# A change to a kernel

A Trainium2 kernel in Tile. Each change is traced through the code before it is run; then its result is given, and at the end why.

## The inputs

The reference program's inputs, by name, type and shape:

~~~text
x: float32 [12500, 128]
src: int32 [212500]
dst: int32 [212500]
edge_weight: float32 [212500]
L0_gnn_W1: float32 [128, 64]
L0_gnn_a_src1: float32 [64]
L0_gnn_a_dst1: float32 [64]
L0_gnn_b1: float32 [64]
L0_gnn_W2: float32 [64, 128]
L0_gnn_a_src2: float32 [128]
L0_gnn_a_dst2: float32 [128]
L0_gnn_b2: float32 [128]
L1_gnn_Wq: float32 [128, 128]
L1_gnn_bq: float32 [128]
L1_gnn_Wk: float32 [128, 128]
L1_gnn_bk: float32 [128]
L1_gnn_Wv: float32 [128, 128]
L1_gnn_bv: float32 [128]
L1_gnn_Wskip: float32 [128, 128]
L1_gnn_bskip: float32 [128]
L1_gnn_Wo: float32 [128, 128]
L1_gnn_bo: float32 [128]
L1_gnn_g1: float32 [128]
L1_gnn_b1: float32 [128]
L1_gnn_Wf1: float32 [128, 512]
L1_gnn_bf1: float32 [512]
L1_gnn_Wf2: float32 [512, 128]
L1_gnn_bf2: float32 [128]
L1_gnn_g2: float32 [128]
L1_gnn_b2: float32 [128]
L2_gnn_Wm: float32 [257, 128]
L2_gnn_bm: float32 [128]
L2_gnn_W1: float32 [256, 128]
L2_gnn_b1: float32 [128]
L2_gnn_W2: float32 [128, 128]
L2_gnn_b2: float32 [128]
~~~

## The kernel

This version passes the check below. Parts that the changes do not touch are left out, as marked.

~~~python
from contextlib import ExitStack
import concourse.bass as bass
import concourse.tile as tile
from concourse import mybir
from concourse.bass import ds
from concourse.masks import make_identity
from concourse._compat import with_exitstack
F32 = mybir.dt.float32
I32 = mybir.dt.int32
BF16 = mybir.dt.bfloat16
F8 = mybir.dt.float8e4
AF = mybir.ActivationFunctionType
# ... lines 13 to 18 left out
P = 128
T = (N + P - 1) // P
NP = T * P
LAST = N - (T - 1) * P
D = 128
HID = 64
H = 8
HD = D // H
FF = 512
CH = (E + P - 1) // P
U = 17
GS = 3
NG = (U + GS - 1) // GS
WB, WF = 3, 3
VW = U + WB + WF
EW = VW * P
RC = (CH + P - 1) // P
CP = RC * P
# ... lines 37 to 43 left out
GT = 7
XB = 7
XW = D + H
HV = HD + 1
BIG = 1.0e30
FAR = 255.0
LN_EPS = 1e-5
SM_EPS = 1e-16
@with_exitstack
def gnn_kernel(ctx, tc, a, out):
    nc = tc.nc
    V, S, GP, PE, SY = nc.vector, nc.scalar, nc.gpsimd, nc.tensor, nc.sync
    PSUM = bass.MemoryType.PSUM
    dram = ctx.enter_context(tc.tile_pool(name="dram", bufs=1, space=bass.MemoryType.DRAM))
    const = ctx.enter_context(tc.tile_pool(name="const", bufs=1))
    psp = tc.tile_pool(name="ps", bufs=2, space=PSUM)
    ps_now = psp.__enter__(), {"mm": 2, "b": 2, "t": 2, "h": 2}
    src_e = dram.tile([EP, 1], F32, name="src_e")
    ew_e = dram.tile([EP, 1], F32, name="ew_e")
    dst_e = dram.tile([EP, 1], F32, name="dst_e")
    firsts_d = dram.tile([NB, 1], F32, name="firsts_d")
    list_d = dram.tile([T, 1], I32, name="list_d")
    gen_d = dram.tile([NP, XW], F32, name="gen_d")
    nf_d = dram.tile([5, P], BF16, name="nf_d")
    ww_d = dram.tile([3, D], BF16, name="ww_d")
    feat_d = dram.tile([T, 5, EW], BF16, name="feat_d")
    last_d = dram.tile([T, 5, EW], BF16, name="last_d")
    ewf_d = dram.tile([3, CP * P], BF16, name="ewf_d")
    first_d = dram.tile([1, (CP + 16) * P], BF16, name="first_d")
    xd = dram.tile([NP, D], F32, name="xd")
    x2d = dram.tile([NP, 2 * D], F32, name="x2d")
    st_d = dram.tile([T, P, VW * P], F8, name="st_d")
    se_d = dram.tile([T, P, VW * P], F8, name="se_d")
    t1 = dram.tile([NP, HID + 2], F32, name="t1")
    t2 = dram.tile([NP, D + 2], F32, name="t2")
    tq = dram.tile([NP, 3 * D], BF16, name="tq")
    tkv = dram.tile([NP, D + XW], F32, name="tkv")
    ts_ = dram.tile([NP, D], F32, name="ts_")
    th = dram.tile([NP, D + 1], F32, name="th")
    ident = const.tile([P, P], F32, name="ident")
    make_identity(nc, ident)
    ones = const.tile([P, P], F32, name="ones")
# ... lines 86 to 89 left out
    GP.iota(jslot_i, pattern=[[1, K]], base=0, channel_multiplier=0)
# ... lines 91 to 93 left out
    GP.iota(nid_i, pattern=[[P, T]], base=0, channel_multiplier=1)
# ... lines 95 to 105 left out
    NOV = const.tile([1, 1], I32, name="NOV")
# ... lines 107 to 109 left out
    def psum(shape, tag, name):
        pool, banks = ps_now
        return pool.tile(shape, F32, tag=tag, name=name, bufs=banks[tag])
    def load(name, shape, src):
        w = const.tile(shape, F32, name="w_" + name)
        SY.dma_start(w, src)
        return w
    def mat(name):
        return load(name, list(a[name].shape), a[name])
# ... lines 119 to 122 left out
    def row(name):
        n = a[name].shape[0]
        return load(name, [P, n], a[name].partition_broadcast(P))
    w1x = const.tile([P, HID + 2], F32, name="w1x")
    w2x = const.tile([HID, D + 2], F32, name="w2x")
    avs = {}
    for wx, cols, n in ((w1x, HID, "1"), (w2x, D, "2")):
        S.dma_start(wx[:, :cols], a["L0_gnn_W" + n])
        avs[n] = const.tile([cols, 2], F32, name="av" + n)
        for i, c in enumerate(("src", "dst")):
            S.dma_start(avs[n][:, i:i + 1],
                        a[f"L0_gnn_a_{c}{n}"].rearrange("(p o) -> p o", o=1))
    work = ctx.enter_context(tc.tile_pool(name="work", bufs=2))
    epool = tc.tile_pool(name="edges", bufs=1)
    ep = epool.__enter__()
    rd_ = ep.tile([T, EW + 2], F32, name="raw_d")
    dd = ep.tile([P, RC * P + 1], F32, name="dd")
    sd = ep.tile([P, RC * P], F32, name="sd")
    ed_ = ep.tile([P, RC * P], F32, name="ed_")
    def rows_of(out, src, step, at, n):
        m = out.shape[1]
        lo = -(-max(0, -at) // step)
# ... lines 145 to 162 stand in the diff
    GP.iota(rd_i[0:1, :k], pattern=[[1, k]], base=-k, channel_multiplier=0)
    k = E - (U * P * (T - 1) - WB * P - 1)
    GP.iota(rd_i[96:, k:], pattern=[[1, EW + 2 - k]], base=4 * NP, channel_multiplier=0)
    GP.memset(dd_i[0:1, 0:1], -1)
    k = E - (P - 1) * RC * P
# ... lines 168 to 177 stand in the diff
        x = xp.tile([P, GT, D], F32, name="x_in", bufs=XB)
        n = min(GT, T - 1 - t0)
        SY.dma_start(x[:, :n, :],
                     a["x"][t0 * P:(t0 + n) * P, :].rearrange("(t p) c -> p t c", p=P))
        if n < GT:
            V.memset(x[:, n, :], 0.0)
            SY.dma_start(x[:LAST, n, :], a["x"][(T - 1) * P:N, :])
        return x
    def three(pool, x, shape, name):
        parts = []
        for i in range(3):
            b = pool.tile(shape, BF16, name=f"{name}b{i}")
            S.copy(b, x)
            parts.append(b)
            if i < 2:
                V.tensor_tensor(x, x, b, ALU.subtract)
        return parts
    def square(pool, x, shape, name):
# ... lines 196 to 198 left out
        hi = pool.tile(shape, BF16, name=name + "hi")
        S.copy(hi, i)
        yield
        lo = pool.tile(shape, BF16, name=name + "lo")
        V.tensor_tensor(lo, i, hi, ALU.subtract)
        yield
        return hi, lo
    blocks = dst_e[0:E, :].rearrange("(b w) o -> b (w o)", w=W)
    def lower(pool, first, target, n, name):
        j1 = pool.tile([n, NB], F32, name=name + "j1")
        nblk = pool.tile([n, 1], F32, name=name + "nb")
        V.tensor_scalar(j1, first[:n, :], target, None, op0=ALU.is_lt, op1=ALU.add,
                        accum_out=nblk)
        blk = pool.tile([n, 1], F32, name=name + "bk")
        V.tensor_scalar(blk, nblk, -1.0, 0.0, op0=ALU.add, op1=ALU.max)
# ... lines 214 to 216 left out
        GP.indirect_dma_start(out=db, out_offset=None, in_=blocks,
# ... lines 218 to 220 left out
        V.tensor_scalar(j2, db, target, None, op0=ALU.is_lt, op1=ALU.add, accum_out=within)
        r = pool.tile([n, 1], F32, name=name + "rw")
        V.scalar_tensor_tensor(r, blk, float(W), within, op0=ALU.mult, op1=ALU.add)
# ... lines 224 to 229 left out
    def chunks(out, x, on):
        o = out.rearrange("p (r b) -> p r b", b=RC)
        for b0 in range(0, RC, 4):
            n = min(4, RC - b0)
# ... lines 234 to 238 left out
    def small_rows(rp):
        ni_ = rp.tile([1, P], I32, name="ni_")
        GP.iota(ni_, pattern=[[1, P]], base=0, channel_multiplier=0)
# ... lines 242 to 245 left out
        hi, lo = yield from square(rp, n_, [1, P], "n2")
        o1 = rp.tile([1, P], BF16, name="o1")
        V.memset(o1, 1.0)
        for k, x in enumerate((hi, lo, m2, o1, o1)):
            SY.dma_start(nf_d[k:k + 1, :], x)
        SY.dma_start(NF, nf_d)
    def weight_rows(pool):
        n = RC * P // 4
# ... lines 254 to 277 left out
    def in_order(wp):
        V.tensor_copy(dd, dd_i)
        yield
        falls = wp.tile([P, RC * P], BF16, name="falls")
        nf = wp.tile([P, 1], F32, name="nf")
        V.scalar_tensor_tensor(falls, dd[:, 1:], 0.0, dd[:, :RC * P], op0=ALU.add, op1=ALU.is_lt,
                               accum_out=nf)
        yield
        V.tensor_copy(sd, sd_i)
# ... lines 287 to 289 left out
        V.tensor_copy(rd_, rd_i)
        V.tensor_scalar_min(unsorted, pf[:1, :1], 1.0)
        yield
        pad_i = wp.tile([1, EP - CP * P], I32, name="pad_i")
        GP.iota(pad_i, pattern=[[1, EP - CP * P]], base=5 * NP, channel_multiplier=0)
        pad = wp.tile([1, EP - CP * P], F32, name="pad")
        V.tensor_copy(pad, pad_i)
        zero = wp.tile([1, EP - CP * P], F32, name="zero")
        GP.memset(zero, 0.0)
        for d, x, y in ((dst_e, dd[:, 1:], pad), (src_e, sd, zero), (ew_e, ed_, zero)):
            SY.dma_start(flat(d), x)
            SY.dma_start(d[CP * P:EP, :].rearrange("(p f) o -> p (f o)", p=1), y)
            yield
    def from_lists():
        k = WB * P + 1
        SY.dma_start(rd_[0:1, k:], dst_e[0:EW + 2 - k, :].rearrange("(p f) o -> p (f o)", p=1))
        at1 = dst_e[U * P - k:U * P - k + 1, :]
        SY.dma_start(rd_[1:, :], bass.AP(at1.tensor, at1.offset, [[U * P, T - 1], [1, EW + 2]]))
        SY.dma_start(sd, flat(src_e))
        SY.dma_start(dd[0:1, 1:], dst_e[0:RC * P, :].rearrange("(p f) o -> p (f o)", p=1))
        before = dst_e[RC * P - 1:RC * P, :]
        SY.dma_start(dd[1:, :], bass.AP(before.tensor, before.offset,
                                        [[RC * P, P - 1], [1, RC * P + 1]]))
    def fixed(wp):
        zb = wp.tile([1, 15 * P], BF16, name="zb")
        GP.memset(zb, 0.0)
        SY.dma_start(first_d[:, 0:P], zb[:, :P])
        SY.dma_start(first_d[:, (CP + 1) * P:], zb)
        none = wp.tile([1, T], I32, name="none")
        GP.memset(none, 0)
# ... lines 320 to 336 stand in the diff
        tid = wp.tile([T, 1], I32, name="tid")
        GP.iota(tid, pattern=[[0, 1]], base=0, channel_multiplier=1)
        tn = wp.tile([P, 1], F32, name="tn")
        V.tensor_copy(tn, tn_i)
        tn1 = wp.tile([P, 1], F32, name="tn1")
        V.tensor_scalar_mul(tn1, tn, -1.0)
        tn2 = wp.tile([P, 1], F32, name="tn2")
        V.tensor_scalar_add(tn2, tn, float(P))
        yield
        w = rd_[:, 1:EW + 1]
        eq = wp.tile([T, EW - P], BF16, name="eq")
        long_ = wp.tile([T, 1], F32, name="long_")
        V.scalar_tensor_tensor(eq, w[:, P:], 0.0, w[:, :EW - P], op0=ALU.add, op1=ALU.is_equal,
                               accum_out=long_)
        yield
        f = wp.tile([T, 2], F32, name="f")
# ... lines 353 to 360 left out
        flag = wp.tile([1, T], F32, name="flag")
        V.tensor_copy(flag, p2[:1, :T])
        zr = wp.tile([1, T], F32, name="zr")
        V.memset(zr, 0.0)
        ord_ = wp.tile([1, T], F32, name="ord_")
        V.tensor_tensor_scan(ord_, flag, zr, 0.0, op0=ALU.add, op1=ALU.add)
        V.tensor_copy(NOV, ord_[:, T - 1:T])
        at = wp.tile([1, T], F32, name="at")
        V.scalar_tensor_tensor(at, flag, -float(2 * T), ord_, op0=ALU.mult, op1=ALU.add)
# ... lines 370 to 377 left out
        at_i = wp.tile([T, 1], I32, name="at_i")
        V.tensor_copy(at_i, p3[:T, 0:1])
        GP.indirect_dma_start(out=list_d, in_=tid, in_offset=None,
# ... lines 381 to 384 left out
        yield from chunks(IDX, sd, V.tensor_copy)
        ch = wp.tile([P, RC * P], F32, name="ch")
        V.tensor_tensor(ch, dd[:, 1:], dd[:, :RC * P], ALU.not_equal)
        yield
        yield from chunks(FIRST, ch, S.copy)
        m = wp.tile([P, RC * P], BF16, name="m")
# ... lines 391 to 394 left out
        V.tensor_scalar(dl, w, tn1[:T, :], FAR, op0=ALU.add, op1=ALU.min)
        V.tensor_scalar_max(dl, dl, -1.0)
        yield
        xb = wp.tile([T, EW], BF16, name="xb")
        S.copy(xb, dl)
        SY.dma_start(feat_d[:, 2, :], xb)
        hi, lo = yield from square(wp, dl, [T, EW], "q")
        for k, y in ((3, hi), (4, lo)):
# ... lines 403 to 405 left out
    def before_gat1(dp, t0, x):
        at = slice(t0, t0 + GT)
        st = dp.tile([P, GT, V.BN_STATS_DIM], F32, name="st")
        for j in range(GT):
            V.bn_stats(st[:, j, :], x[:, j, :])
        yield
        mv = dp.tile([P, GT, V.BN_AGGR_DIM], F32, name="mv")
        for j in range(GT):
# ... lines 414 to 421 left out
        pm = psum([P, 512], "h", "pm")[:, :GT * (HID + 2)].rearrange("p (t c) -> p t c", t=GT)
        for j0, n in ((0, 4), (4, GT - 4)):
            h = dp.tile([P, 4, D], F32, name="h")
            for j in range(n):
                t = t0 + j0 + j
# ... lines 427 to 439 left out
        r = dp.tile([P, GT, HID + 2], F32, name="r")
        V.memset(r[:, :, HID:HID + 1], 1.0)
        S.copy(r[:, :, :HID], pm[:, :, :HID])
        V.tensor_copy(AM[:, at, :], pm[:, :, HID:])
        yield
        V.tensor_copy(r[:, :, HID + 1:], AM[:, at, 0:1])
        SY.dma_start(t1[t0 * P:(t0 + GT) * P, :].rearrange("(t p) c -> p t c", p=P), r)
# ... lines 447 to 451 left out
        V.scalar_tensor_tensor(MX, e0, 0.2, e0, op0=ALU.mult, op1=ALU.max)
# ... lines 453 to 456 left out
            V.tensor_copy(ADX[:, :, i, :], am)
            if i < 2:
                V.tensor_tensor(am, am, ADX[:, :, i, :], ALU.subtract)
    def run(gens, every, also):
        gens, live, more, turn = iter(gens), [], True, 0
        while more or live or also:
            if more and turn % every == 0:
                g = next(gens, None)
                more = g is not None
                if more:
                    live.append(g)
            live = [g for g in live if next(g, live) is not live]
            also = [g for g in also if next(g, also) is not also]
            turn += 1
    unsorted = const.tile([1, 1], I32, name="unsorted")
# ... lines 472 to 478 stand in the diff
        SY.dma_start(wqkv[:, i * D:(i + 1) * D], a["L1_gnn_W" + c])
        SY.dma_start(brow[:, i * D:(i + 1) * D], line(a["L1_gnn_b" + c]))
    b01, b02 = row("L0_gnn_b1"), row("L0_gnn_b2")
    wskip, wo = mat("L1_gnn_Wskip"), mat("L1_gnn_Wo")
    wf1 = mat("L1_gnn_Wf1")
    wf2 = load("wf2", [P, FF // P, D], a["L1_gnn_Wf2"].rearrange("(k p) c -> p k c", p=P))
    bskip = col("L1_gnn_bskip")
    bf1 = load("bf1", [P, FF // P], a["L1_gnn_bf1"].rearrange("(k p) -> p k", p=P))
    bo = load("bo", [1, D], line(a["L1_gnn_bo"]))
    SY.dma_start(brow[:, 4 * D:], line(a["L1_gnn_bf2"]))
    g1, bn1, g2, bn2 = col("L1_gnn_g1"), col("L1_gnn_b1"), row("L1_gnn_g2"), row("L1_gnn_b2")
    wres = const.tile([P, D], F32, name="wres")
    wd = load("wd", [P, D], a["L2_gnn_Wm"][0:D, :])
    ws = load("ws", [P, D], a["L2_gnn_Wm"][D:2 * D, :])
    bm = row("L2_gnn_bm")
# ... lines 494 to 499 left out
    with tc.tile_pool(name="prepared", bufs=1) as wp, tc.tile_pool(name="before", bufs=3) as dp:
        def fold(wx, rows_, cols, n):
# ... lines 502 to 504 left out
            wt = wp.tile([cols, rows_], F32, name="wt" + n)
# ... lines 506 to 512 left out
        def folds():
            for _ in range(40):
                yield
            yield from fold(w2x, HID, D, "2")
# ... lines 517 to 521 left out
            wt = wp.tile([P, D], F32, name="wst")
# ... lines 523 to 527 left out
            V.tensor_add(wres, pv, ident)
            pv = psum([P, P], "mm", "pv")
            PE.matmul(pv[:1, :], bskip, wo, start=True, stop=True)
            yield
            V.tensor_add(brow[:, 3 * D:4 * D], pv[:1, :], bo)
            yield
        for _ in fold(w1x, P, HID, "1"):
            pass
        def others():
            for _ in range(4):
                yield
            yield from in_order(wp)
            yield from prepared(wp)
        def tiles():
            for i in range(T // GT):
                if 2 <= i < T // GT - XB + 2:
# ... lines 544 to 551 stand in the diff
        with tc.tile_pool(name="prep", bufs=1) as pp:
            n_over = nc.values_load(NOV[0:1, 0:1], min_val=0, max_val=T)
            with tc.For_i(0, n_over) as i:
                t = nc.values_load(LIST[0:1, ds(i, 1)], min_val=0, max_val=T - 1)
                db = pp.tile([SP_, SF], F32, name="db")
                SY.dma_start(db, dst_e[0:E, :].rearrange("(p f) o -> p (f o)", p=SP_))
                fb = pp.tile([SP_, SF // W], F32, name="fb")
                V.tensor_copy(fb, db.rearrange("p (b w) -> p b w", w=W)[:, :, 0])
                SY.dma_start(firsts_d.rearrange("(p b) o -> p (b o)", p=SP_), fb)
                first = pp.tile([P, NB], F32, name="first")
                SY.dma_start(first, firsts_d.rearrange("b o -> (b o)").partition_broadcast(P))
                tg = pp.tile([P, 1], F32, name="tg")
                V.tensor_copy(tg, nid[:, ds(t, 1)])
                r0 = lower(pp, first, tg, P, "pa")
                tg1 = pp.tile([P, 1], F32, name="tg1")
                V.tensor_scalar_add(tg1, tg, 1.0)
# ... lines 568 to 570 left out
                V.tensor_copy(ROWG[:, ds(t, 1)], r0)
                V.tensor_copy(DEGG[:, ds(t, 1)], dg)
# ... lines 573 to 578 left out
                V.tensor_scalar(NCH[0:1, ds(i, 1)], mxi, K.bit_length() - 1, None,
                                op0=ALU.arith_shift_right)
    def w_(shape, name, bufs=None):
        return work.tile(shape, F32, name=name, bufs=bufs)
    def norm(src, rs, nm):
        st = w_([P, V.BN_STATS_DIM], "st")
        V.bn_stats(st, src)
# ... lines 586 to 595 left out
        S.activation(h, x, AF.Relu, bias=NM[:, t:t + 1], scale=RS[:, t:t + 1])
        return h
    def pre(t, x):
        yield from norm(x, RS[:, t:t + 1], NM[:, t:t + 1])
# ... lines 600 to 602 left out
    def features(src, t, c=D):
        x = w_([P, c], "x", 4)
        if src is not a["x"] or t < T - 1:
            SY.dma_start(x, src[rows(t), :])
        else:
            V.memset(x, 0.0)
            SY.dma_start(x[:LAST, :], src[t * P:N, :])
        return x
    def transposed(src, cols=D):
        pt = psum([P, 512], "mm", "pt")
        PE.transpose(pt[:cols, :P], src, ident)
        yield
        o = w_([P, P], "tp", bufs=4)
# ... lines 616 to 627 left out
    def rows(t):
        return slice(t * P, (t + 1) * P)
    def gat_begin(t, hT, wx, c, table):
# ... lines 631 to 637 left out
        SY.dma_start(table[rows(t), :], r[:, :c + 2])
# ... lines 639 to 650 left out
    def gat_end(r, c, bias):
# ... lines 652 to 655 left out
        V.scalar_tensor_tensor(o[:, :c], r[:, :c], z, bias, op0=ALU.mult, op1=ALU.add)
        return o[:, :c]
    def after_gat1(t, r, x):
        o = gat_end(r, HID, b01)
        S.activation(o, o, AF.Relu)
        yield
        oT = yield from transposed(o, HID)
        yield from gat_begin(t, oT, w2x, D, t2)
    def after_gat2(t, r, x):
# ... lines 665 to 668 left out
        SY.dma_start(x2d[rows(t), :], xx)
        yield
        hT = yield from transposed((yield from pre(t, xx[:, :D])))
# ... lines 672 to 678 left out
        r = w_([P, D + XW], "kv")
# ... lines 680 to 683 left out
        SY.dma_start(tkv[rows(t), :], r)
# ... lines 685 to 690 left out
        SY.dma_start(tq[rows(t), :], q3)
    def after_attn(t, r, x):
# ... lines 693 to 714 left out
        yield from norm(po, rs, nm)
        y = w_([P, D], "y")
        S.activation(y, po, AF.Identity, bias=nm, scale=rs)
# ... lines 718 to 739 left out
        yield from norm(p2, rs2, nm2)
        u = w_([P, D], "u")
        S.activation(u, p2, AF.Identity, bias=nm2, scale=rs2)
# ... lines 743 to 745 left out
        SY.dma_start(xd[rows(t), :], u)
        hT = yield from transposed((yield from pre(t, u)))
# ... lines 748 to 752 left out
        SY.dma_start(ts_[rows(t), :], r)
    def after_max(t, r, x):
        yield
        hT = yield from transposed(act_norm(t, x))
# ... lines 757 to 762 left out
        has = w_([P, 1], "has")
# ... lines 764 to 766 left out
        gT = yield from transposed(g)
# ... lines 768 to 780 left out
        SY.dma_start(xd[rows(t), :], x)
        yield
        yield from norm(x, RS[:, t:t + 1], NM[:, t:t + 1])
# ... lines 784 to 786 left out
        SY.dma_start(th[rows(t), :], h3)
    def after_sum(t, r, x):
# ... lines 789 to 793 left out
        V.scalar_tensor_tensor(o, r[:, :D], z, x, op0=ALU.mult, op1=ALU.add)
# ... lines 795 to 799 left out
    def listed(table, c, begin, chunk, wid, ew=False, dt=F32):
        with tc.tile_pool(name="loop", bufs=1) as lp, tc.tile_pool(name="edge", bufs=1) as ed:
            acc = lp.tile([P, XW], F32, name="l_acc")
# ... lines 803 to 811 left out
            res = lp.tile([P, XW], F32, name="l_res")
            st = {"acc": acc, "m": m, "s": s, "ad": adt, "q": qt, "q3": q3, "h": hr, "deg": deg, "ed": ed,
                  "res": res}
            n_over = nc.values_load(NOV[0:1, 0:1], min_val=0, max_val=T)
            with tc.For_i(0, n_over) as i:
                t = nc.values_load(LIST[0:1, ds(i, 1)], min_val=0, max_val=T - 1)
                n = nc.values_load(NCH[0:1, ds(i, 1)], min_val=0, max_val=E // K + 1)
                end = begin(t, st)
                V.tensor_copy(at, ROWG[:, ds(t, 1)])
                V.tensor_copy(deg, DEGG[:, ds(t, 1)])
                V.tensor_copy(rem, deg)
                with tc.For_i(0, n):
                    pos = lp.tile([P, K], F32, name="l_pos")
                    V.tensor_scalar(pos, jslot, at, float(E - 1), op0=ALU.add, op1=ALU.min)
                    pos_i = lp.tile([P, K], I32, name="l_pos_i")
                    V.tensor_copy(pos_i, pos)
                    def fetch(src, name):
                        f = lp.tile([P, K], F32, name=name)
                        for j in range(K):
                            GP.indirect_dma_start(
                                out=f[:, j:j + 1], out_offset=None, in_=src,
                                in_offset=bass.IndirectOffsetOnAxis(ap=pos_i[:, j:j + 1], axis=0))
                        return f
                    idf = fetch(src_e, "l_idf")
                    idx = lp.tile([P, K], I32, name="l_idx")
                    V.tensor_copy(idx, idf)
                    if ew:
                        st["ew"] = fetch(ew_e, "l_ew")
                    g = ed.tile([P, K, c], dt, name="l_g")
                    for j in range(K):
                        GP.indirect_dma_start(
                            out=g[:, j, :], out_offset=None, in_=table,
                            in_offset=bass.IndirectOffsetOnAxis(ap=idx[:, j:j + 1], axis=0))
                    mk = ed.tile([P, K], F32, name="mk")
                    V.tensor_scalar(mk, jslot, rem, None, op0=ALU.is_lt)
                    ng = ed.tile([P, K], F32, name="ng")
                    V.tensor_scalar(ng, mk, BIG, -BIG, op0=ALU.mult, op1=ALU.add)
                    chunk(g, mk, ng, st)
                    V.tensor_scalar_add(at, at, float(K))
                    V.tensor_scalar_add(rem, rem, -float(K))
                end()
                SY.dma_start(gen_d[ds(t * P, P), :wid], res[:, :wid])
    def gat_listed(table, c):
        def begin(t, st):
            h, m, s, acc, ad, res = (st[k] for k in ("h", "m", "s", "acc", "ad", "res"))
            SY.dma_start(h[:, :c + 2], table[ds(t * P, P), :])
            V.tensor_copy(ad, AD[:, ds(t, 1)])
            V.tensor_copy(acc[:, :c], h[:, :c])
            V.memset(s[:, 0:1], 1.0)
            V.tensor_copy(m[:, 0:1], MX[:, ds(t, 1)])
            def end():
                V.tensor_copy(res[:, :c], acc[:, :c])
                V.tensor_copy(res[:, c:c + 1], s[:, 0:1])
            return end
        def chunk(g, mk, ng, st):
            m, s, acc, ad, ed = (st["m"][:, 0:1], st["s"][:, 0:1], st["acc"][:, :c], st["ad"],
                                 st["ed"])
            e = ed.tile([P, K], F32, name="e")
            V.tensor_scalar(e, g[:, :, c + 1], ad, None, op0=ALU.add)
            V.scalar_tensor_tensor(e, e, 0.2, e, op0=ALU.mult, op1=ALU.max)
            V.tensor_add(e, e, ng)
# ... lines 873 to 884 left out
            V.scalar_tensor_tensor(s, s, corr, cs, op0=ALU.mult, op1=ALU.add)
# ... lines 886 to 889 left out
            V.scalar_tensor_tensor(acc, acc, corr, red[:, :c], op0=ALU.mult, op1=ALU.add)
        listed(table, c + 2, begin, chunk, c + 1)
    def attn_listed():
        def begin(t, st):
            SY.dma_start(st["q3"], tq[ds(t * P, P), :])
# ... lines 895 to 897 left out
            def end():
                V.tensor_copy(st["res"], st["acc"])
            return end
        def chunk(g, mk, ng, st):
# ... lines 902 to 920 left out
            red = ed.tile([P, XW], F32, name="redh")
# ... lines 922 to 925 left out
        listed(tkv, D + XW, begin, chunk, XW)
    def plain_listed(table, c, init, ew, chunk):
        def begin(t, st):
            V.memset(st["acc"], init)
            def end():
                V.tensor_copy(st["res"][:, :D], st["acc"][:, :D])
                V.tensor_copy(st["res"][:, D:D + 1], st["deg"])
# ... lines 933 to 936 left out
    def max_chunk(g, mk, ng, st):
        acc, ew, ed = st["acc"][:, :D], st["ew"], st["ed"]
        for j in range(K):
            V.scalar_tensor_tensor(g[:, j, :], st["ww"], ew[:, j:j + 1], g[:, j, :],
                                   op0=ALU.mult, op1=ALU.add)
# ... lines 942 to 958 left out
    def one_hot(out, pm):
        S.activation(out, pm[:, :out.shape[1], :], AF.Relu, scale=-1.0, bias=ones[:, 0:1],
# ... lines 961 to 971 left out
    RG = 4
    RU = RG * NG
    def last_rows(pool):
        tn_i = pool.tile([T, 1], I32, name="tn_i", bufs=1)
        V.tensor_scalar(tn_i, nid_i[:T, 0:1], -P, None, op0=ALU.mult)
        tn1 = pool.tile([T, 1], F32, name="tn1", bufs=1)
# ... lines 978 to 980 left out
        o1 = pool.tile([T, n], BF16, name="lo1", bufs=1)
        V.memset(o1, 1.0)
        for c0 in range(0, EW, n):
            n = min(n, EW - c0)
            rd_ = pool.tile([T, 4 * P + 1], F32, name="lrd")
            k = max(0, WB * P - c0)
            if k:
                V.memset(rd_[0:1, :k], -1.0)
            if k < n + 1:
                e0 = c0 + k - WB * P
                SY.dma_start(rd_[0:1, k:n + 1],
                             dst_e[e0:e0 + n + 1 - k, :].rearrange("(p f) o -> p (f o)", p=1))
            at1 = dst_e[(U - WB) * P + c0:(U - WB) * P + c0 + 1, :]
# ... lines 994 to 997 left out
            lst = pool.tile([T, 4 * P], F32, name="lst")[:, :n]
            V.tensor_tensor(lst, rd_[:, 1:n + 1], rd_[:, :n], ALU.not_equal)
            yield
            dl = pool.tile([T, 4 * P], F32, name="ldl")[:, :n]
            V.tensor_scalar(dl, rd_[:, :n], tn1, FAR, op0=ALU.add, op1=ALU.min)
            yield
            V.tensor_scalar(dl, dl, -1.0, -FAR, op0=ALU.max, op1=ALU.add)
            yield
            V.tensor_tensor(dl, dl, lst, ALU.mult)
            yield
            V.tensor_scalar_add(dl, dl, FAR)
            yield
            xb = pool.tile([T, 4 * P], BF16, name="lxb")[:, :n]
            S.copy(xb, dl)
            hi, lo = yield from square(pool, dl, [T, n], f"lq{n}")
            for k, y in enumerate((o1[:, :n], o1[:, :n], xb, hi, lo)):
                SY.dma_start(last_d[:, k, c0:c0 + n], y)
            yield
    class Pass:
        feats, bufs = feat_d, 18
        chain_at, e2_at, tile_at = None, None, None
        tail, e2_last = (0, 0, 0), None
        banks = {}
        source, width = None, D
        made, whole = True, True
        def __init__(self):
            self.rhs, self.gs, self.f, self.fa, self.x, self.n0 = {}, {}, {}, {}, {}, {}
            self.st, self.se, self.acc = {}, {}, {}
        def load(self, u):
            yield
        def load2(self, u):
            yield
        def x_load(self, t):
            if self.source is not None:
                self.x[t] = features(self.source, t, self.width)
            yield
        def gather(self, u, i):
            c, n = groups_of(u)[i]
            g = self.pool.tile([P, GS, self.wid], self.dt, name="g", bufs=self.bufs)
            for j in range(n):
                k = u * U + c + j
                GP.indirect_dma_start(
# ... lines 1040 to 1057 left out
        def batches(self, t):
            ws = [w for w in range(VW) if 0 <= t * U + w - WB < CH]
            return [ws[i:i + 4] for i in range(0, len(ws), 4)]
        def batch(self, t, b, n):
# ... lines 1062 to 1066 left out
            if self.whole:
                se = self.pool.tile([P, 4, P], F32, name="sef", bufs=3)[:, :len(ws), :]
# ... lines 1069 to 1074 left out
            yield
            if not self.whole:
                se = self.se[t][:, at, :]
            if self.made:
                S.copy(se, self.se[t][:, at, :])
            else:
                one_hot(se, pm)
            if not self.whole and b == n - 1:
                SY.dma_start(se_d[t], self.se[t].rearrange("p w n -> p (w n)"))
            yield
            for j, w in enumerate(ws):
                x, i = self.rhs[t * U + w - WB]
                m = x.shape[2]
                PE.matmul(acc[:, :m], se[:, j, :], x[:, i, :], start=(b == 0 and j == 0),
                          stop=(b == n - 1 and j == len(ws) - 1))
            yield
        def ends(self, t, post):
            acc = self.acc.pop(t)
            gt = self.pool.tile([P, XW], F32, name="gt")
            SY.dma_start(gt[:, :self.wids], gen_d[rows(t), :self.wids])
            self.gt = gt
            r = yield from self.result(t, acc)
            yield
            yield from post(t, r, self.x.pop(t, None))
        def listed_too(self, t, r):
            w = self.wids
            V.copy_predicated(r[:, :w], FLAG[:, t:t + 1].to_broadcast([P, w]), self.gt[:, :w])
        def summed(self, acc, w):
            r = self.pool.tile([P, XW], F32, name="r")
            if self.whole:
                S.copy(r[:, :w], acc[:, :w])
                yield
            else:
                r3 = self.pool.tile([P, 2, XW], F32, name="r3")
                S.copy(r3[:, :, :w], acc[:, w:3 * w].rearrange("p (i c) -> p i c", i=2))
                yield
                V.tensor_add(r[:, :w], acc[:, :w], r3[:, 0, :w])
                V.tensor_add(r[:, :w], r[:, :w], r3[:, 1, :w])
            return r
    def edge_pass(name, table, wid, dt, wids, work_of, post, extra=()):
        nonlocal ps_now
        w = work_of
        with tc.tile_pool(name=name, bufs=2) as pool, \
                tc.tile_pool(name="ps_" + name, bufs=1, space=PSUM) as pp, tc.manual_schedule():
            ps_now, w.pool, w.table, w.wid, w.dt, w.wids = (pp, w.banks), pool, table, wid, dt, wids
            cal = {}
            def at(r, rank, g):
                cal.setdefault(r, []).append((rank, g))
            for u in range(T):
                r0 = u * RU
                at(r0 - RU, 0, w.load(u))
                at(r0 + RU - 4 - w.tail[0] * (u == T - 1), 0, w.load2(u))
                for i, _ in enumerate(groups_of(u)):
                    at(r0 - RU + i * RG, 0, w.gather(u, i))
                    at(r0 + i * RG, 5, w.e1(u, i))
                    if w.e2_at is not None:
                        e2_at = w.e2_at if u < T - 2 else w.e2_last or w.e2_at
                        at(r0 + e2_at[i] - w.tail[0] * (u == T - 1), 4, w.e2(u, i))
                if w.chain_at is not None:
                    at(r0 + w.chain_at - w.tail[0] * (u == T - 1), 3, w.chain(u))
                n = len(w.batches(u))
                rt = r0 + w.tile_at
                loads = rt - RU
                rt -= w.tail[1] * (u == T - 2) + w.tail[2] * (u == T - 1)
                at(min(loads, rt + RU - 9 - 3 * (n - 1) - 2), 0, w.tile_load(u))
                at(rt, 0, w.x_load(u))
                for b in range(n):
                    at(rt + RU - 9 - 3 * (n - 1 - b), 2, w.batch(u, b, n))
                at(rt + RU - 4, 1, w.ends(u, post))
            for g in extra:
                at(0, 1, g(pool))
            live, r = [], min(cal)
            while live or cal:
                live += cal.pop(r, [])
                live.sort(key=lambda g: g[0])
                live = [g for g in live if next(g[1], live) is not live]
                r += 1
    def nodes_of(pool, u):
        f = pool.tile([5, EW], BF16, name="fe", bufs=2)
        SY.dma_start(f[:, :U * P], feat_d[u, :, WB * P:(WB + U) * P])
        if u > 0:
            SY.dma_start(f[:, U * P:(U + WF) * P], feat_d[u - 1, :, (WB + U) * P:])
        if u + 1 < T:
            SY.dma_start(f[:, (U + WF) * P:], feat_d[u + 1, :, :WB * P])
        return f
    def spread(u, f, sts, c, n, each):
        todo = [(u, c, c, n)]
        if u > 0 and c < WF:
            todo.append((u - 1, c, U + c, min(n, WF - c)))
        lo = max(c, U - WB)
        if u + 1 < T and lo < c + n:
            todo.append((u + 1, lo, U + WF + lo - (U - WB), c + n - lo))
        pm = {}
        lag = 0 if f is None else 2
        for i in range(len(todo) + lag):
# ... lines 1170 to 1174 left out
            if lag and 1 <= i <= len(todo):
                _, _, at, m = todo[i - 1]
# ... lines 1177 to 1188 left out
    def logits(pool, k, h, u):
        g = -(-U // k)
        lg = pool.tile([P, k, g + 2, h], F32, name="lg", bufs=4)
# ... lines 1192 to 1206 left out
    def node_max(pool, lg, n0, k, h, pb):
# ... lines 1208 to 1211 left out
        def forward():
            s0, n, lt = todo
            V.tensor_tensor_scan(fw[:, s0 * P:(s0 + n) * P], n0[:, s0 * P:(s0 + n) * P],
                                 lt[:r, :n, :].rearrange("p j e -> p (j e)"),
                                 fw[:, s0 * P - 1:s0 * P] if s0 else 0.0,
                                 op0=ALU.add, op1=ALU.max)
# ... lines 1218 to 1231 left out
        V.tensor_tensor_scan(bw[:, ::-1], n0[:, P + 1:w + 1][:, ::-1], fw[:, P:][:, ::-1], 0.0,
                             op0=ALU.add, op1=ALU.max)
# ... lines 1234 to 1247 left out
    class gat(Pass):
        chain_at, e2_at, tile_at = RU + 5, range(RU + 13, 2 * RU + 1, 2), 2 * RU
        def __init__(self, c, source=None):
# ... lines 1251 to 1256 left out
            self.lg, self.am, self.p, self.lo, self.hs = {}, {}, {}, {}, {}
# ... lines 1258 to 1267 left out
        def e1(self, u, i):
# ... lines 1269 to 1283 left out
            yield from spread(u, self.f[u], self.st[u], c0, n, each)
            S.copy(lg[:, 0, 1 + c0:1 + c0 + n, :], self.gs[u, i][:, :n, c + 1:c + 2])
            if c0 + n - 1 == last:
                if not self.made:
                    SY.dma_start(st_d[u], self.st[u].rearrange("p w n -> p (w n)"))
                am = self.am[u] = pool.tile([P, U, 2], F32, name="am", bufs=3)
                n = last + 1
                V.tensor_reduce(am[:, :n, :],
                                ex[:, :6 * n].rearrange("p (c s v) -> p c v s", s=3, v=2),
                                AX.X, ALU.add)
            yield
        def chain(self, u):
# ... lines 1296 to 1301 left out
            pb = yield from node_max(pool, lg, self.n0[u], 1, 1, ps_)
            ml = pool.tile([P, 2, U], F32, name="ml")
            V.tensor_tensor(ml[:, 0, :n], am[:, :n, 0], pb[:, 0, :n, 0], ALU.add)
            V.tensor_tensor(ml[:, 1, :n], am[:, :n, 0], lg[:, 0, 1:1 + n, 0], ALU.add)
# ... lines 1306 to 1314 left out
            lo = self.lo[u] = pool.tile([P, U, 2], F32, name="lo")
            fi = FIRST[:, u * U:u * U + n]
            V.tensor_mul(lo[:, :n, 0], p[:, 1, :n], fi)
            S.copy(lo[:, :n, 1], fi)
            yield
        def e2(self, u, i):
            pool, c, w = self.pool, self.c, self.w
            c0, m = groups_of(u)[i]
            if self.whole:
                xs = pool.tile([P, GS, w], F32, name="xf", bufs=14)
# ... lines 1325 to 1329 left out
            if self.whole:
                S.copy(x[:, :, c + 1:], self.lo[u][:, c0:c0 + m, :])
            else:
                yield
                S.copy(x[:, :, c + 1:], self.lo[u][:, c0:c0 + m, :])
                xs = pool.tile([P, GS, 3 * w], BF16, name="xs", bufs=12)
                yield from split_in_place(xs[:, :m, :], x, w)
# ... lines 1337 to 1339 left out
        def tile_load(self, t):
            yield from super().tile_load(t)
            hs = self.hs[t] = self.pool.tile([P, self.c + 2], F32, name="hs_", bufs=3)
            SY.dma_start(hs, self.table[rows(t), :])
            yield
        def result(self, t, acc):
            pool, c, w = self.pool, self.c, self.w
            r = yield from self.summed(acc, w)
# ... lines 1348 to 1350 left out
            V.scalar_tensor_tensor(r[:, :c + 1], self.hs[t][:, :c + 1], corr, r[:, :c + 1],
                                   op0=ALU.mult, op1=ALU.add)
            self.listed_too(t, r)
            return r
    class attn(Pass):
        bufs, source, width = 17, x2d, 2 * D
        chain_at, tile_at = RU + 7, 2 * RU + 2
        e2_at = [RU + 15 + r for r in (0, 2, 4, 6, 7, 11)]
        tail, e2_last = (11, 12, 29), range(RU + 15, RU + 21)
# ... lines 1360 to 1363 left out
        def load(self, u):
            self.st[u] = self.node_hots(u)
            for t in (u, u + 1):
                if t < T and t not in self.q:
                    self.q[t] = self.pool.tile([P, 3 * D], BF16, name="q", bufs=5)
                    SY.dma_start(self.q[t], tq[rows(t), :])
# ... lines 1370 to 1373 left out
        def e1(self, u, i):
# ... lines 1375 to 1380 left out
            def each(k, t, st, first, stop):
                if first:
                    qe.append(by4("qe", "qe"))
# ... lines 1384 to 1386 left out
            yield from spread(u, None, self.st[u], c0, n, each)
# ... lines 1388 to 1391 left out
        def chain(self, u):
# ... lines 1393 to 1397 left out
            pb = yield from node_max(pool, lg, self.n0[u], 3, H, ps_)
# ... lines 1399 to 1404 left out
        def e2(self, u, i):
# ... lines 1406 to 1409 left out
            xs = pool.tile([P, GS, XW], F32, name="xf", bufs=14)
# ... lines 1411 to 1414 left out
        def result(self, t, acc):
            r = yield from self.summed(acc, XW)
            self.listed_too(t, r)
            return r
    class maximum(Pass):
        feats, bufs, source, made = last_d, 20, xd, False
# ... lines 1421 to 1425 left out
        def load(self, u):
            pool = self.pool
            e0, n = u * U * P, chunks_of(u) * P
            w = self.w[u] = pool.tile([9, U * P], BF16, name="w", bufs=3)
            for i in range(3):
                SY.dma_start(w[3 * i:3 * i + 3, :n], ewf_d[:, e0:e0 + n])
            n0 = self.n0[u] = pool.tile([P, U * P], BF16, name="n0", bufs=3)
            SY.dma_start(n0[:, :n], first_d[0, P + e0:P + e0 + n].partition_broadcast(P))
            yield
        def e1(self, u, i):
# ... lines 1436 to 1445 left out
            fm = pool.tile([P, GS, P], F32, name="fm", bufs=4)
            V.tensor_tensor_scan(fm[:, :m, :].rearrange("p j e -> p (j e)"), self.n0[u][:, cols],
                                 pg, self.prev, op0=ALU.add, op1=ALU.max)
# ... lines 1449 to 1454 left out
            ft = pool.tile([P, GS, D + 1], F32, name="xf", bufs=12)
# ... lines 1456 to 1460 left out
        def result(self, t, acc):
            r = yield from self.summed(acc, D + 1)
            self.listed_too(t, r)
            return r
    class total(maximum):
        bufs, made = 24, True
# ... lines 1467 to 1473 left out
                self.rhs[u * U + c0 + j] = self.gs[u, i], j
            yield
    some_r = nc.values_load(some[0:1, 0:1], min_val=0, max_val=T + 1)
    with tc.If(some_r > 0):
        unsorted_r = nc.values_load(unsorted[0:1, 0:1], min_val=0, max_val=1)
        with tc.If(unsorted_r > 0):
            sort_edges(tc, a, dram, psum, ident, None, src_e, ew_e, dst_e)
            from_lists()
            with tc.tile_pool(name="again", bufs=1) as wp:
                none = wp.tile([1, T], I32, name="none_")
                V.memset(none, 0)
                SY.dma_start(list_d.rearrange("(p t) c -> p (t c)", p=1), none)
                for _ in prepared(wp):
                    pass
        places()
        gat_listed(t1, HID)
    epool.__exit__(None, None, None)
    psp.__exit__(None, None, None)
    edge_pass("gat1", t1, HID + 2, F32, HID + 1, gat(HID), after_gat1, [last_rows, weight_rows])
    gat_listed(t2, D)
    edge_pass("gat2", t2, D + 2, F32, D + 1, gat(D, a["x"]), after_gat2)
    attn_listed()
    edge_pass("attn", tkv, D + XW, F32, XW, attn(), after_attn)
    with tc.tile_pool(name="wwp", bufs=1) as wp:
        ww = wp.tile([P, D], F32, name="ww")
        SY.dma_start(ww, a["L2_gnn_Wm"][2 * D, :].partition_broadcast(P))
        def with_ww(g, mk, ng, st):
            st["ww"] = ww
            max_chunk(g, mk, ng, st)
        plain_listed(ts_, D, -BIG, True, with_ww)
    edge_pass("max", ts_, D, F32, D + 1, maximum(), after_max)
    plain_listed(th, D + 1, 0.0, False, sum_chunk)
    edge_pass("sum", th, D + 1, F32, D + 1, total(), after_sum)
def sort_edges(tc, a, dram, psum, ident, tri, src_e, ew_e, dst_e):
    nc = tc.nc
    V, S, G, PE, SY = nc.vector, nc.scalar, nc.gpsimd, nc.tensor, nc.sync
    B = SP_
    cnt_d = dram.tile([NP, 1], F32, name="cnt_d")
    start_d = dram.tile([NP, 1], F32, name="start_d")
    rank_d = dram.tile([E, 1], F32, name="rank_d")
    def at(ix):
        return bass.IndirectOffsetOnAxis(ap=ix[:, 0:1], axis=0)
    def col(ap, e, n):
        return ap[ds(e, n)].rearrange("(p o) -> p o", o=1)
    with tc.tile_pool(name="sort", bufs=1) as sp:
# ... lines 1519 to 1525 left out
        with tc.For_i(0, E, B) as e:
            dc = sp.tile([B, 1], I32, name="dc")
            SY.dma_start(dc, col(a["dst"], e, B))
            dr = sp.tile([B, B], I32, name="dr")
            SY.dma_start(dr, a["dst"][ds(e, B)].partition_broadcast(B))
# ... lines 1531 to 1542 left out
            V.scalar_tensor_tensor(last, rk, 1.0, tot, op0=ALU.add, op1=ALU.is_lt)
            V.scalar_tensor_tensor(last, last, float(NP), dcf, op0=ALU.mult, op1=ALU.add)
# ... lines 1545 to 1548 left out
            SY.dma_start(rank_d[ds(e, B), :], rk)
            G.indirect_dma_start(out=cnt_d, out_offset=at(to), in_=tot, in_offset=None,
                                 bounds_check=NP - 1, oob_is_err=False)
# ... lines 1552 to 1554 left out
        V.tensor_tensor_scan(run, cnt, zero, 0.0, op0=ALU.add, op1=ALU.add)
# ... lines 1556 to 1562 left out
        V.tensor_tensor_scan(runs, tots, zrow, 0.0, op0=ALU.add, op1=ALU.add)
# ... lines 1564 to 1569 left out
        V.tensor_scalar(run, run, base, None, op0=ALU.add)
        SY.dma_start(start_d.rearrange("(p t) o -> p (t o)", p=P), run)
        with tc.For_i(0, E, B) as e:
            dc = sp.tile([B, 1], I32, name="dc2")
            SY.dma_start(dc, col(a["dst"], e, B))
            sc = sp.tile([B, 1], I32, name="sc2")
            SY.dma_start(sc, col(a["src"], e, B))
            wc = sp.tile([B, 1], F32, name="wc2")
            SY.dma_start(wc, col(a["edge_weight"], e, B))
            rk = sp.tile([B, 1], F32, name="rk2")
            SY.dma_start(rk, rank_d[ds(e, B), :])
# ... lines 1581 to 1588 left out
            for dst, val in ((dst_e, dcf), (src_e, scf), (ew_e, wc)):
                G.indirect_dma_start(out=dst, out_offset=at(to), in_=val, in_offset=None,
                                     bounds_check=E - 1, oob_is_err=False)
_INS = [
    "x", "src", "dst", "edge_weight",
# ... lines 1594 to 1600 left out
def kernel(**inputs):
    import numpy as np
    import concourse.bacc as bacc
    from concourse.bass_utils import run_bass_kernel_spmd
    nc = bacc.Bacc("TRN2", target_bir_lowering=False, num_devices=1)
    arrays, aps = {}, {}
    for name in _INS:
        v = np.ascontiguousarray(inputs[name])
        arrays[f"in_{name}"] = v
        aps[name] = nc.dram_tensor(f"in_{name}", v.shape, mybir.dt.from_np(v.dtype),
# ... lines 1611 to 1616 left out
~~~

## The check

Each version is built for the chip and then run in the instruction-level simulator with its race detector on. The run must end, and the outputs must be finite and agree with the reference within bounds. A version can fail by a data race, a semaphore race, a deadlock, NaN or inf, wrong values, a read of memory that it has not written, or a refusal by the build. The simulator fills memory that was never written with NaN and refuses most reads of bytes that still belong to an earlier tile. Tile gives a tile its slot at its first write; tiles of one tag take their slots in the order in which the code first writes them, while other ready work may be reordered; a deadlock over slots is found when the kernel is built. The race detector takes semaphore waits and drains, with what follows from them, as order. Queue order serves between TensorE's matmuls and transposes, except in the row-tile case below; on another engine it does not order a compute instruction's write after an earlier compute instruction's read, whatever the distance. It also counts as data races, when nothing orders them, two engines on one PSUM bank and 32-partition quadrant, reads included; two matmuls from different row tiles of one tiling mode into one bank and quadrant; and two Pool instructions in which different Q7 cores both read or both write the same 16 partitions, the cores being counted from each operand's start partition. A wait on an engine's compute instruction covers its earlier compute instructions. Most reads of SBUF or PSUM bytes last written under another tensor's name are refused, padding included.

## Change 1, to the kernel above

~~~diff
--- before.py
+++ after.py
@@ -145,18 +145,18 @@
         hi = (E - at - m) // step + 1
         if lo > 0:
             k = -at
-            S.dma_start(out[0:1, k:], src[0:m - k].rearrange("(p f) -> p f", p=1))
+            SY.dma_start(out[0:1, k:], src[0:m - k].rearrange("(p f) -> p f", p=1))
         while lo < min(hi, n):
             k = min(hi, n) - lo
             k = k // 16 * 16 or k
             first = src[at + lo * step:at + lo * step + 1]
-            S.dma_start(out[lo:lo + k, :],
+            SY.dma_start(out[lo:lo + k, :],
                         bass.AP(first.tensor, first.offset, [[step, k], [1, m]]))
             lo += k
         for p in range(lo, n):
             k = E - at - p * step
             if k > 0:
-                S.dma_start(out[p:p + 1, :k],
+                SY.dma_start(out[p:p + 1, :k],
                             src[E - k:E].rearrange("(p f) -> p f", p=1))
     rd_i, dd_i, sd_i = (t.bitcast(I32) for t in (rd_, dd, sd))
     k = WB * P + 1
@@ -168,10 +168,6 @@
     GP.iota(dd_i[96:, k + 1:], pattern=[[1, RC * P - k]], base=4 * NP, channel_multiplier=0)
     GP.memset(sd_i[96:, k:], 0)
     GP.memset(ed_[96:, k:], 0.0)
-    rows_of(dd_i, a["dst"], RC * P, -1, P)
-    rows_of(sd_i, a["src"], RC * P, 0, P)
-    rows_of(rd_i, a["dst"], U * P, -WB * P - 1, T)
-    rows_of(ed_, a["edge_weight"], RC * P, 0, P)
     xpool = tc.tile_pool(name="xin", bufs=1)
     xp = xpool.__enter__()
     def x_in(t0):
@@ -320,17 +316,10 @@
         SY.dma_start(list_d.rearrange("(p t) c -> p (t c)", p=1), none)
         o1 = wp.tile([T, EW], BF16, name="o1")
         GP.memset(o1, 1.0)
-        z = wp.tile([P, 7 * XW], F32, name="zeros")
-        GP.memset(z, 0.0)
         yield
         for k in (0, 1):
             SY.dma_start(feat_d[:, k, :], o1)
             yield
-        gz = gen_d.rearrange("(p t) c -> p (t c)", p=P)
-        for k in range(T // 7):
-            SY.dma_start(gz[:, k * 7 * XW:(k + 1) * 7 * XW], z)
-            if k % 2:
-                yield
     def prepared(wp):
         tn_i = wp.tile([P, 1], I32, name="tn_i")
         GP.iota(tn_i, pattern=[[0, 1]], base=0, channel_multiplier=P)
@@ -472,7 +461,15 @@
     some = const.tile([1, 1], I32, name="some")
     order = tc.manual_schedule()
     order.__enter__()
-    xs_in = [x_in(t0) for t0 in range(0, XB * GT, GT)]
+    xs_in = [x_in(0)]
+    rows_of(dd_i, a["dst"], RC * P, -1, P)
+    xs_in.append(x_in(GT))
+    rows_of(rd_i, a["dst"], U * P, -WB * P - 1, T)
+    xs_in.append(x_in(2 * GT))
+    rows_of(sd_i, a["src"], RC * P, 0, P)
+    xs_in.append(x_in(3 * GT))
+    rows_of(ed_, a["edge_weight"], RC * P, 0, P)
+    xs_in += [x_in(t0) for t0 in range(4 * GT, XB * GT, GT)]
     wqkv = const.tile([P, 3 * D], F32, name="wqkv")
     brow = const.tile([1, 5 * D], F32, name="brow")
     for i, c in enumerate("qkv"):
@@ -544,8 +541,8 @@
                     xs_in.append(x_in((i - 2 + XB) * GT))
                 yield before_gat1(dp, i * GT, xs_in[i])
         run(tiles(), 5, [others(), fixed(wp), small_rows(wp), folds()])
+        V.tensor_tensor(some, NOV, unsorted, ALU.add)
         logits_of_loops(dp)
-        V.tensor_tensor(some, NOV, unsorted, ALU.add)
     xpool.__exit__(None, None, None)
     order.__exit__(None, None, None)
     def places():
~~~

### Trace

1. The diff, hunk by hunk.
- Hunk 1: the three `dma_start` calls in `rows_of` move from `S` to `SY`. Destinations `dd`, `sd`, `rd_`, `ed_` and access patterns unchanged.
- Hunk 2: the four `rows_of(...)` calls leave their place after the GpSimd fills.
- Hunk 3: in `fixed`, tile `z` (tag "zeros", pool `wp`), its memset and the loop of DMAs `z` to `gen_d` are removed, with their `yield`s.
- Hunk 4: the `rows_of` calls return inside `tc.manual_schedule()`, interleaved with `x_in(0)`, `x_in(GT)`, `x_in(2 * GT)`, `x_in(3 * GT)`, in the order `dd_i`, `rd_i`, `sd_i`, `ed_`. Tag "x_in", `bufs=XB`.
- Hunk 5: `V.tensor_tensor(some, NOV, unsorted, ALU.add)` moves ahead of `logits_of_loops(dp)`.

2. Hunk 1, legality. Each transfer is a plain copy: `a["dst"]` and `a["src"]` go into the `bitcast(I32)` views (`sort_edges` loads the same inputs into I32 tiles from `SY`), and `a["edge_weight"]` into the F32 `ed_`. The Trainium skill, page "DMA: Bandwidth & Descriptors", ties cast and accumulate to the GpSimd queue and counts SP and ACT both as hardware descriptor queues. No cast occurs, so `SY` is legal for all three.

3. Hunks 2 and 4, overlap with the fills. Do the DMAs and the GpSimd fills write common bytes, and in which order? `GP.iota(dd_i[96:, k + 1:], ...)` covers partitions 96 to 127; `rows_of` writes whole rows up to `hi` and then `out[p:p + 1, :k]` with `k = E - at - p * step`. For p = 127 and `at = -1` this k is `E + 1 - 127 * RC * P`, the fill's `k + 1`, so row 127 is split without overlap. The full rows from 96 on are overwritten in the filled columns, fill first, DMA second. The calls only move later in program order, so the fill still precedes the DMA; Tile tracks the write after write on tile `dd` and emits the wait for whichever queue issues it. The same holds for `sd_i[96:, k:]`, `ed_[96:, k:]` and `rd_i[96:, k:]`.

4. First readers of those tiles. `in_order` reads `dd_i`, `sd_i`, `rd_i` through `V.tensor_copy(dd, dd_i)` and its followers, and `ed_` in `SY.dma_start(flat(d), x)`. It is driven by `run(...)`, which is traced after the new `rows_of` calls. Writers precede readers, under the same tile names as before.

5. Slots of "x_in". Offsets 0, 7, 14, 21 are written singly, then `range(28, 49, 7)` gives 28, 35, 42: seven tiles for `XB = 7` slots, the same seven as `range(0, 49, 7)`. None needs a release, so no `rows_of` DMA queues on `SY` behind a load that needs a slot. The eighth tile comes from `x_in((i - 2 + XB) * GT)` at i = 2, offset 49, as before. Can the `SY` queue block in a cycle? The `rows_of` DMAs depend on GpSimd iota and memset only, and those read nothing loaded by `SY`. No cycle forms.

6. Hunk 3, effect on the interleave. `fixed` ends some turns earlier in `run`: `also = [g for g in also if next(g, also) is not also]` drops it once exhausted. Other generators advance one step per turn regardless, so `others()` with its 4 idle turns and `folds()` with its 40 keep their positions. The removed DMAs carried data waits on the memset of `z` only; `z` had no other reader. `wp` shrinks by 7 × 136 × 4 = 3808 bytes per partition.

7. Hunk 3, what the loop wrote. `XW = 128 + 8 = 136`. `gz` views `gen_d` as 128 partitions of T × 136 values; trip k covers columns k × 952 to (k + 1) × 952: trip 0 is 0 to 952, trip 1 is 952 to 1904. N is among the lines left out. `tiles()` covers the nodes by `range(T // GT)` with `GT = 7`, and `x_in` handles tile T − 1 as the last of a group, so T is a multiple of 7 and the last trip ended at T × 136. The loop zeroed all of `gen_d`.

8. Who else writes `gen_d`? One printed line: `SY.dma_start(gen_d[ds(t * P, P), :wid], res[:, :wid])` in `listed`, inside `tc.For_i(0, n_over)`, with `t` taken from `LIST`. `n_over` is loaded from `NOV`, the last element of the running sum of `flag`, so only flagged tiles receive rows. For the first pass `gat_listed(t1, HID)` also stands inside `tc.If(some_r > 0)`. With `NOV` at 0 and sorted edges nothing is written at all. A write to `gen_d` in the omitted lines is not shown; the printed zero loop was the only writer that covered every row.

9. Who reads it? `ends`: `SY.dma_start(gt[:, :self.wids], gen_d[rows(t), :self.wids])`, scheduled for every tile by `at(rt + RU - 4, 1, w.ends(u, post))` in `for u in range(T)`, with no condition on the flag. In "gat1", `wids = HID + 1 = 65`: t = 0 reads rows 0 to 127, columns 0 to 64; t = 7 reads rows 896 to 1023; t = T − 1 reads the last 128 rows. For each unflagged t these bytes have no writer. The windowed path (`batches`, `WB`, `WF`) serves ordinary tiles and the list holds the exceptions, so unflagged tiles are expected, and the first of them meets the unwritten rows in "gat1".

10. What the read becomes. The simulator fills unwritten memory with NaN, so the bytes meant for `gt[:, :65]` are NaN for all 128 partitions. Does it reach an output? `listed_too` runs `V.copy_predicated(r[:, :w], FLAG[:, t:t + 1].to_broadcast([P, w]), self.gt[:, :w])`. With the flag 0, `r` keeps the value it had before; with the flag set, the rows were written by `listed` at the same width (`c + 1`, `XW`, `D + 1` against `wids`). The output values would therefore agree with the reference. The fault is the access: a DMA reads DRAM never written, and `copy_predicated` then takes that tile as an input. `gt` itself is written by the DMA under its own name, so no stale tile bytes are involved. Whether the stop is reported at the DMA as unwritten memory or as NaN in an operand, the Trainium skill does not say; the DMA read comes first in either case.

11. Hunk 5. `NOV` is written in `prepared` (`V.tensor_copy(NOV, ord_[:, T - 1:T])`) and `unsorted` in `in_order`; `run` loops until `also` is empty, so both are traced before the add. Operands are [1, 1] I32 at partition 0, one quadrant, on VectorE. The body of `logits_of_loops` is partly left out; its printed lines touch `MX`, `ADX`, `am`, and neither `NOV` nor `unsorted`. `some` is read later by `nc.values_load(some[0:1, 0:1], ...)`, after its write.

12. Weighing. Hunks 1, 2, 4 and 5 close on program order and tile dependencies. Hunk 3 leaves `gen_d` unwritten for every unflagged tile while `ends` loads it unconditionally, on every schedule, first in the "gat1" pass. The check names a read of unwritten memory as a failure, and that read precedes any use of the NaN. NaN reported on the way ranks second; a pass remains possible if the NaN is tolerated, since the predicate discards it. The forecast is a failure at the `gen_d` load.

Verdict before the run: it reads memory that it has not written, or goes out of bounds (chance of passing: 27 in 100).

### Result

The version produced NaN or inf.

~~~text
NonfiniteError: gen_d_68 has 8320 nan elements, 100%
~~~

## Trying a fix

Steps 9 and 10 found this fault. The message's 8320 elements of `gen_d_68`, all NaN, are 128 × 65, one `ends` load at the "gat1" width. Every unflagged row needs finite contents, so `fixed` must zero `gen_d` again before `listed` writes it.

~~~diff
--- before.py
+++ after.py
@@ -317,8 +317,15 @@
         o1 = wp.tile([T, EW], BF16, name="o1")
         GP.memset(o1, 1.0)
+        z = wp.tile([P, 7 * XW], F32, name="zeros")
+        GP.memset(z, 0.0)
         yield
         for k in (0, 1):
             SY.dma_start(feat_d[:, k, :], o1)
             yield
+        gz = gen_d.rearrange("(p t) c -> p t c", p=P).rearrange("p t c -> p (t c)") if False else gen_d.rearrange("(p t) c -> p (t c)", p=P)
+        for k in range(T // 7):
+            SY.dma_start(gz[:, k * 7 * XW:(k + 1) * 7 * XW], z)
+            if k % 2:
+                yield
     def prepared(wp):
         tn_i = wp.tile([P, 1], I32, name="tn_i")
~~~

The T // 7 stores cover all T × 136 columns of each of the 128 partitions, and `run` exhausts `fixed` before any `ends` load. Tile `z` takes back 3808 bytes per partition, which the kernel before the change also held. The moved `rows_of` loads and the earlier `some` add have not yet been shown sound by a complete run, so a race among them could have been hidden; their tile dependencies make that unlikely. Chance of passing: 91 in 100.

The patched version passed the check.

The run confirms that zeroed rows end the stop; the patched version was not run on a chip. The patch cures the read by taking back hunk 3 whole, while the other hunks stay, passed together but not proven singly. "`fixed` must zero `gen_d` again" is too strong: stores elsewhere before `places()` would also serve. Full coverage rests on T being a multiple of 7, which is inferred from `x_in` and `tiles()` because N is left out. The `if False` branch is dead text.

## Why change 1 failed

The simulator fills memory that was never written with NaN, and it stopped the run at those bytes, whatever a later predicate discards; the 8320 elements in the message are the part of `gen_d` that one load takes. Before the change the unconditional load in `ends` was protected by the zero loop in `fixed`, which needed no flag.

On a chip the load would fetch stale bytes, but `V.copy_predicated(r[:, :w], FLAG[:, t:t + 1]...)` takes `gt` only for flagged tiles, likely those that `listed` wrote (the writer of `FLAG` is left out), so only the checker objects; not run.

The trace in hindsight. The forecast was right about the failure and the load, but not about its kind: the verdict named a read of unwritten memory, and the result was NaN or inf. Steps 8 and 9 decided it and hold: a writer for flagged tiles against a load for all. Step 12 wrongly ranked a report of NaN second. The result settles the doubt of step 10: the stop names `gen_d`, not `gt`, and is worded as NaN. It also settles that the predicate does not save the run. Step 7 inferred T as a multiple of 7 with N left out, and the restored loop rests on the same inference. Step 3 took the overlap of fills and DMAs from left-out N and E; steps 8 and 11 rested partly on left-out lines. The trace named no second fault, and the patched version's pass showed none.

To carry over. When a change removes a fill of a DRAM scratch tile, list the remaining writers with their conditions against every load of it. Under this check a load issued for all tiles needs written rows even where `copy_predicated` later discards them.
